# A change to a kernel

A Trainium2 kernel in raw Bass. Each change is traced through the code before it is run; then its result is given, and at the end why.

## The inputs

From the reference program:

~~~python
kernel_name = 'mk_metaformer_d2_conv_nhwc768_r4_6e9143'
~~~

The reference program's inputs, by name, type and shape:

~~~text
x: float32 [8, 16, 16, 192]
L0_conv_w_qkv: float32 [576, 192]
L0_conv_b_qkv: float32 [576]
L0_conv_w_proj: float32 [192, 192]
L0_conv_b_proj: float32 [192]
L0_ffn_Wg: float32 [32, 192]
L0_ffn_e_bias: float32 [32]
L0_ffn_W_gate_up: float32 [32, 192, 928]
L0_ffn_W_down: float32 [32, 464, 192]
L0_ffn_Wsg: float32 [192, 928]
L0_ffn_Wsu: float32 [192, 928]
L0_ffn_Wsd: float32 [928, 192]
L1_conv_Wq: float32 [192, 192]
L1_conv_bq: float32 [192]
L1_conv_Wk: float32 [192, 192]
L1_conv_bk: float32 [192]
L1_conv_Wv: float32 [192, 192]
L1_conv_bv: float32 [192]
L1_conv_Wo: float32 [192, 192]
L1_conv_bo: float32 [192]
L1_ffn_norm1_w: float32 [192]
L1_ffn_w_qkv: float32 [192, 288]
L1_ffn_w_out: float32 [192, 192]
L1_ffn_norm2_w: float32 [192]
L1_ffn_w_router: float32 [192, 16]
L1_ffn_w_gate_up: float32 [16, 192, 768]
L1_ffn_w_down: float32 [16, 384, 192]
~~~

## The kernel

This version passes the check below. Parts that the changes do not touch are left out, as marked.

~~~python
from contextlib import ExitStack
import numpy as np
import concourse.bass as bass
from concourse import mybir
P = 128
B, IMG, C = 8, 16, 192
NT = B * IMG * IMG // P
TOK = NT * P
NH, HD = 12, 16
WIN = 7
KC, KP, KH = 2, C // 2, C - P
E0, I0, IS0, TOP0, CAP = 32, 464, 928, 6, 48
SLOT = 64
NPAIR = E0 // 2
# ... lines 15 to 17 left out
E1, FF, NKV = 16, 384, 3
REP = NH // NKV
DC1 = FF // P
NSORT = 2 * TOK // P + E1
KW0 = 11 * IMG
BIG = 3.0e38
NEG = -1.0e30
RING = 5
REG = TOK // P
NBLOCK = E1 * REG + 1
WRING = 6
TURN = 12
WSLOTS = TURN
TILES = (2 * TOK + E1 * (P - 1)) // P
LAST = TILES - (NSORT // TURN - 1) * TURN
EARLY = 12
TOKC, FIRST, ROW1 = C + KH, C + KH + 1, C + KH + 2
# ... lines 35 to 41 left out
I32 = mybir.dt.int32
# ... lines 43 to 46 left out
CF = {}
CB = {}
def _lay(table, items):
    at = 0
    for name, n in items:
        table[name] = (at, n)
# ... lines 53 to 59 stand in the diff
    f = np.zeros((P, NCF), np.float32)
    b = np.zeros((P, NCB), np.float32)
    p = np.arange(P)
    def put(arr, table, name, val):
        at, n = table[name]
        arr[:, at:at + n] = np.asarray(val, np.float32).reshape(P, n) if np.ndim(val) > 1 else val
    put(f, CF, "ident", np.eye(P))
    put(f, CF, "iota_slot", np.arange(CAP))
    put(f, CF, "iota_tok", np.arange(P))
    s = np.arange(2)[None, :, None] * P + p[:, None, None]
    inv = (1.0 / np.float32(10000.0) ** (np.arange(0, HD, 2, dtype=np.float32) / HD)).astype(np.float32)
    ang = (s.astype(np.float32) * inv[None, None, :]).astype(np.float32)
    put(f, CF, "cos", np.concatenate([np.cos(ang), np.cos(ang)], 2).reshape(P, -1))
    put(f, CF, "sin", np.concatenate([np.sin(ang), np.sin(ang)], 2).reshape(P, -1))
    put(f, CF, "tiles", np.arange(16) * P)
    put(f, CF, "sorted", np.arange(NSORT))
# ... lines 76 to 85 stand in the diff
    put(b, CB, "identb", np.eye(P))
    put(b, CB, "tri", (p[:, None] < p[None, :]))
    put(b, CB, "ones", 1.0)
    start = np.clip(np.arange(IMG) - WIN // 2, 0, IMG - WIN)
    axis, token = np.arange(IMG)[None, None, :], np.arange(2)[None, :] * P + p[:, None]
    lies, sees_n, sees_w = (np.zeros((P, 2, 2, IMG)) for _ in range(3))
    for n, at in enumerate((token // IMG, token % IMG)):
        lies[:, :, n] = axis == at[:, :, None]
        first = start[at][:, :, None]
        sees_n[:, :, n] = np.where((axis >= first) & (axis < first + WIN), 0.0, NEG)
    sees_w[:, :, 0] = np.where(lies[:, :, 0] > 0, 0.0, NEG)
    put(b, CB, "lies", lies.reshape(P, -1))
    put(b, CB, "sees_n", sees_n.reshape(P, -1))
    put(b, CB, "sees_w", sees_w.reshape(P, -1))
    c0 = np.where(p[:, None] >= p[None], 0.0, NEG)
    put(b, CB, "mask_c0", np.tile(c0, (1, 4)))
    k2 = np.arange(2 * P)
    put(b, CB, "mask_c1", np.tile(np.where(P + p[:, None] >= k2[None], 0.0, NEG), (1, 2)))
    put(b, CB, "tokinfo", np.stack([np.zeros(P), p, np.ones(P), np.ones(P), p, np.ones(P)], 1))
# ... lines 105 to 148 left out
def build(nc, d, out):
    ctx = ExitStack()
    with ctx:
        def sb(name, shape, dt=F32):
            return ctx.enter_context(nc.sbuf_tensor(name, shape, dt))
# ... lines 154 to 157 left out
        def cst(name):
            at, n = CF[name]
            return cf[:, at:at + n]
# ... lines 161 to 163 left out
        ident = cst("ident")
        x_all = sb("x_all", [P, NT, C])
        m_rows2 = sb("m_rows2", [P, 2, 2, ROW1])
        mask12_all = sb("mask12_all", [P, NT, 2, E1], BF16)
        before_all = sb("before_all", [P, NT + 1, E1], BF16)
        w12_all = sb("w12_all", [P, NT, 2])
# ... lines 170 to 178 left out
        R = sb("R", [P, RALL])
# ... lines 180 to 189 left out
        ring = [carve(GUW0 + DNW0, False) for _ in range(2)]
# ... lines 191 to 193 left out
        def half(k):
# ... lines 195 to 257 left out
        ids_f = sb("ids_f", [P, NPAIR])
        ids_i = sb("ids_i", [P, NPAIR], I32)
# ... lines 260 to 267 left out
        xs_words = sb("xs_words", [P, WRING * ROW1])
        xs = xs_words[:, 0:2 * C].rearrange("p (r c) -> p r c", r=2)
        xf = xs_words[:, :].rearrange("p (r c) -> p r c", r=WRING)
        qk_window = R[:, 0:4 * NH * HD].rearrange("p (r e) -> p r e", e=HD)
        at = 4 * NH * HD
        u_all = R[:, at:at + NT * C].rearrange("p (n c) -> p n c", n=NT)
        at += NT * C
# ... lines 275 to 286 left out
        y_back = R[:, at:at + 2 * NT * C].rearrange("p (k n c) -> p k n c", k=2, n=NT)
        at += WSLOTS * W1
        assert at <= RALL - 4 * FF
        rope_c = xs_words[:, 0:15 * HD].rearrange("p (h e) -> p h e", e=HD)
        rope_s = sb("rope_s", [P, 15, HD])[:, :, :]
        v_causal = sb("v_causal", [P, 2, NKV, HV])
# ... lines 293 to 299 stand in the diff
        cmp3 = sb("cmp3", [P, NSORT, E1])
        slot_g = sb("slot_g", [P, 2, E1])
        slot_m = sb("slot_m", [P, 3, 2, E1])
        slots = sb("slots", [P, 3, 2])
        slots2 = sb("slots2", [P, 2, 2, 2], I32)
        tile_e = sb("tile_e", [P, NSORT])
        tile_ei = sb("tile_ei", [P, NSORT], I32)
# ... lines 307 to 313 stand in the diff
        early = sb("early", [P, E1 + 2])
        ahead_by = sb("ahead_by", [P, E1])
        h1 = R[:, RALL - 4 * FF:RALL].rearrange("p (r f) -> p r f", r=4)
        BK = [ctx.enter_context(nc.psum_tensor(f"bank{j}", [P, 512], F32)) for j in range(8)]
        S0, S1, T0, T1, O0, O1, M0, M1 = BK
        PT, OB = [T0, T1], [O0, O1]
        LOGITS, RANKS = M1[:, 2 * C:2 * C + 2 * E1], M1[:, 2 * C + 2 * E1:2 * C + 4 * E1]
        TOTAL = M1[:, 2 * C + 4 * E1:2 * C + 5 * E1]
        def score_bank(a, u):
            return ((S0, M0, S1) if a is CAUSAL else (S0, S1, M0))[u % 3]
        POS, IDS = 2 * C, 2 * C + 2 * E0
        GU = [(S0, S1), (O0, O1)]
        GATE = [(T0, T1), (O0, O1), (S0, S1)]
# ... lines 327 to 333 stand in the diff
            if name not in S:
                S[name] = sem(name)
            return S[name]
# ... lines 337 to 352 left out
            eng.wait_ge(psem(name, a), count(a, name, i, k))
        for n in ("cf_loaded", "cb_loaded", "x0_loaded", "x1_loaded", "x_loaded", "wqkv_loaded", "wproj_loaded", "router_loaded",
                  "shared_loaded", "wsd_loaded", "wc_loaded",
# ... lines 356 to 366 stand in the diff
            s(f"b_rows{j}")
        for j in range(WSLOTS):
            s(f"weights{j}")
# ... lines 370 to 372 left out
        for j in range(WRING):
# ... lines 374 to 403 left out
        def piece_cols(pieces, width):
            order = sorted(range(len(pieces)), key=lambda c: -pieces[c][1])
# ... lines 406 to 419 left out
        def split_qk(a, i, link):
# ... lines 421 to 425 left out
            def part(side, at, n=1):
                r0, rows = ((q0, nq), (k0, nk), (row0, nq + nk))[side]
                return qk_parts[:, r0:r0 + rows, at:at + n, :]
            def one(side, at, n=1):
                return part(side, at, n).rearrange("p r s e -> p r (s e)")
            def first():
# ... lines 432 to 438 left out
            def last():
                link.inc(nc.vector.tensor_tensor(one(0, 4), fq, one(0, 1), ALU.subtract))
                link(nc.vector.tensor_tensor(one(1, 5), fk, one(1, 1), ALU.subtract))
# ... lines 442 to 444 left out
            def places_k():
                nc.vector.tensor_copy(one(1, 2), one(1, 1))
                nc.vector.tensor_copy(part(1, 3, 2), part(1, 0).to_broadcast([P, nk, 2, HD])).then_inc(psem("parts"), 1)
            return [first,
                    lambda: link(nc.vector.tensor_tensor(f, f, one(2, 0), ALU.subtract)),
                    lambda: link(nc.vector.tensor_copy(one(2, 1), f)),
                    last, places_q, places_k]
        def sight(side, a):
            for t in range(2):
                r0 = qk_rows(a, t)[side]
                name = "lies" if side else "sees_n" if a is NEIGH else "sees_w"
                nc.vector.tensor_copy(qk_parts[:, r0:r0 + NH, 6:8, :].rearrange("p r s e -> p r (s e)"),
                                      cstb(name, t * 2 * HD, 2 * HD).unsqueeze(1).to_broadcast([P, NH, 2 * HD]))
# ... lines 458 to 576 left out
        def attention_dve(dve, a, i, link, between={}):
# ... lines 578 to 607 left out
        def attention_act(act, a, i, before={}, last=lambda: None, turned=lambda: None):
# ... lines 609 to 651 left out
        def transpose_rows(rows, first, second):
            nc.tensor.transpose(M0[:, first:first + P], rows[:, 0:P], ident)
            for k in range(2):
                ins = nc.tensor.matmul(M0[half(k), second:second + P], rows[:, P:C], ident, start=True, stop=True)
            return ins
        def rows_of(k, t):
            return slice(0, P) if k == 0 else half(t)
        def transpose_pair(pe, src, bank=M0):
# ... lines 660 to 664 left out
        def copy_pair(dst, bank=M0):
            return nc.scalar.activation(dst[:, :, :], bank[0:KP, :].rearrange("p (k t) -> p k t", k=KC), ACT.Copy)
        def qk_banks(a, i):
            return enumerate((S0, S1) if a is NEIGH or i == 0 else (M0, M1) if i == 1 else (O1, O1))
        def v_bank(a, i, t):
            return OB[t][:, 0:C] if a is NEIGH or i == 0 else (M1 if i == 1 else O1)[:, t * C:(t + 1) * C]
        def conv_qk_pe(pe, a, src, w, i, tiles=(0, 1)):
            for t, bank in qk_banks(a, i):
                if t not in tiles:
# ... lines 674 to 689 left out
        def conv_qk_dve(dve, a, brow, i, tiles=(0, 1)):
            dst = qk_window if a is WINDOW else qk
            for t, bank in qk_banks(a, i):
                if t not in tiles:
# ... lines 694 to 708 left out
        def turns(eng, n, body, first=0):
            with eng.Fori(first, n - 1) as i:
                body(i, True)
            body(n - 1, False)
        def tile_x(i, t):
            return x_all[:, bass.ds(2 * i + t, 1), :].rearrange("p a c -> p (a c)")
        def image_x(i):
            return x_all[:, bass.ds(2 * i, 2), :]
        def two(psum_cols):
            return psum_cols.rearrange("p (t c) -> p t c", t=2)
        def add_bias(link, i):
            link(nc.vector.tensor_tensor(image_x(i), image_x(i),
                                         brow[:, 3 * C:4 * C].unsqueeze(1).to_broadcast([P, 2, C]), ALU.add))
        def ln_stats(link, i, ready, mv=mean_var):
# ... lines 723 to 729 left out
        def ln_apply(dst, i, mv=mean_var, rs=rstd):
            for t in range(2):
                ins = nc.vector.tensor_scalar(dst[:, t, 0:C], tile_x(i, t), mv[:, t, 0:1], rs[:, t:t + 1],
                                              ALU.subtract, ALU.mult)
            return ins
        sx = sorted_x[0:NBLOCK * P, :].rearrange("(n p) c -> n p c", p=P)
        sz = sorted_x[0:E1 * REG * P, :].rearrange("(i n p) c -> i p n c", i=B, p=P)
        ty = [token_y[k * TOK:(k + 1) * TOK, :].rearrange("(n p) c -> p n c", p=P) for k in range(2)]
# ... lines 738 to 741 left out
        def _(sp):
# ... lines 743 to 754 left out
            sp.dma_start(x_all[:, 4:NT, :], x_d[:, 4:NT, :]).then_inc(s("x_loaded"), 16)
# ... lines 756 to 758 left out
                sp.dma_start(ring_dn[j % RING], d["ffn0_dn"][j]).then_inc(s(f"weights{RING + j % RING}"), 16)
            for j in range(2):
                load_gate_up(j)
                load_down(j)
# ... lines 763 to 776 stand in the diff
                load_gate_up(j)
                load_down(j)
            for j0 in range(RING, NPAIR, 2):
# ... lines 780 to 783 left out
                for j in range(j0, last):
                    sp.wait_ge(s("b_y"), (j - RING) // 2 + 1)
# ... lines 786 to 788 left out
            def load_weights(t, j, ready=lambda: None):
                expert = sp.value_load(tile_ei[0:1, bass.ds(t, 1)], min_val=0, max_val=E1 - 1)
                ready()
                sp.dma_start(w1_ring[j], d["ffn1_w"][bass.ds(expert, 1)].rearrange("a p w -> (a p) w"))\
                    .then_inc(s(f"weights{j}"), 16)
            def load_rows(t, j, ready=lambda: None):
                block = sp.value_load(tile_bi[0:1, bass.ds(t, 1)], min_val=0, max_val=NBLOCK - 1)
                ready()
                sp.dma_start(xf[:, j, :], sx[bass.ds(block, 1)].rearrange("a p c -> (a p) c"))\
                    .then_inc(s(f"f_loaded{j}"), 16)
            sp.wait_ge(s("e_tiles"), 1)
            load_weights(0, 0)
            sp.wait_ge(s("scattered0"), 64 * (B // 2))
            sp.wait_ge(s("scattered1"), 64 * (B // 2 - 1))
            for t in (0, 1):
                load_rows(t, t)
            for t in (1, 2):
                load_weights(t, t)
            for t in (2, 3):
                load_rows(t, t)
            load_weights(3, 3)
            for t in (4, 5):
                load_rows(t, t)
# ... lines 812 to 818 stand in the diff
                rows_ahead(t, t)
            sp.wait_ge(s("e_tiles"), 2)
            sp.wait_ge(s("scattered1"), 64 * (B // 2))
            def f_body(n, more, first=False):
                for j in range(0, TURN, 2):
                    for r in range(2):
                        if (more or j + r + 4 + WRING < LAST) and (j or not first):
                            rows_ahead(n * TURN + j + r + 4, (j + r + 4) % WRING)
                    for r in range(2):
                        t = n * TURN + j + r
                        if more:
# ... lines 830 to 837 stand in the diff
                for k in range(2):
                    sp.dma_start(y_back[:, k, n0:n1, :], ty[k][:, n0:n1, :]).then_inc(s(f"back{b}"), 16)
            o = out.rearrange("(n p) c -> p n c", p=P)
            for n in range(NT):
                sp.wait_ge(s("g_out"), n + 1)
                sp.dma_start(o[:, n, :], x_all[:, n, :]).then_inc(s("stored"), 16)
            sp.wait_ge(s("stored"), 16 * NT)
        @block.gpsimd
        def _(pool):
            def root(link, src, eps, dst=rstd):
                link(nc.gpsimd.tensor_tensor(dst[:, :], src, cst("neg")[:, eps:eps + 2], ALU.add))
                return nc.gpsimd.tensor_tensor(dst[:, :], dst[:, :], cst("neg")[:, 0:2], ALU.pow)
# ... lines 850 to 855 left out
            def a_body(i, more):
                link = Links(pool, s("a_pool"), i, 2)
                link.base = link.base + 1
                if more:
                    a_root(link, 2 * i + 2, EPS6)
                    a_root(link, 2 * i + 3, EPS5)
# ... lines 862 to 868 stand in the diff
                                        in_offset=bass.IndirectOffsetOnAxis(ids_i[:, j:j + 1], 0))\
                    .then_inc(s(f"b_rows{j // 2}"), 16)
            pool.wait_ge(s("a_done"), B + 1)
# ... lines 872 to 882 left out
            def c_onehot(i, t):
                for j in range(NPAIR):
                    ins = nc.gpsimd.tensor_scalar(comb_s[i % 2][:, t, j, :], cst("iota_tok"), ids_rel[:, j:j + 1], None,
# ... lines 886 to 888 left out
                link(nc.gpsimd.tensor_tensor(ids_rel[:, :], ids_rel[:, :], cst("back").to_broadcast([P, NPAIR]),
                                             ALU.add))
            def c_scatter(m):
                pool.wait_ge(s("c_slots"), m + 1)
                for k in range(2):
                    for t in range(2):
                        pool.indirect_dma_start(out=sorted_x[:, :],
                                                out_offset=bass.IndirectOffsetOnAxis(slots_i(m)[:, k, t:t + 1], 0),
# ... lines 897 to 899 left out
            pool.wait_ge(s("b_y"), 6)
# ... lines 901 to 904 left out
            pool.wait_ge(s("zeroed"), 16 * (B + 1))
            for i in range(-1, B):
# ... lines 907 to 919 left out
                if i >= 2:
                    c_scatter(i - 2)
                if 0 <= i < B - 3:
# ... lines 923 to 942 stand in the diff
                act.wait_ge(s("a_xT"), k)
                copy_pair(headT, S0).then_inc(s("a_xTc"), 1)
            a_head(0, 1)
            run(qk_copies_act(act, NEIGH, 0))
            def a_body(i, more):
                attention_act(act, NEIGH, i, last=lambda: a_head(i + 1, i + 2))
                act.wait_ge(s("a_tT"), i + 1)
                nc.scalar.activation(xnT_all[:, :, :], M0[:, :].rearrange("p (k t) -> p k t", k=KC), ACT.Copy)\
                    .then_inc(s("a_tTc"), 1)
                act.wait_ge(s("a_logits"), i + 1)
                nc.scalar.activation(expl[:, :, :], two(M1[:, 0:2 * E0]), ACT.Exp, scale=-1.0).then_inc(s("a_expl"), 1)
# ... lines 954 to 959 left out
                nc.scalar.activation(scratch[:, 12:13], cst("neg")[:, 0:1], ACT.Exp)
# ... lines 961 to 963 left out
            def b_rows(jj):
                act.wait_ge(s("b_xT"), jj + 1)
                nc.scalar.activation(xsT[:, :, :, :], M0[:, :].rearrange("p (r k t) -> p r k t", r=2, k=KC),
                                     ACT.Copy).then_inc(s("b_xTc"), 1)
# ... lines 968 to 978 left out
            def w_head(m):
                act.wait_ge(s("w_xT"), m + 1)
                copy_pair(headT, O1 if m > 1 else (S0, M1)[m]).then_inc(s("w_xTc"), 1)
            def c_head(m):
                act.wait_ge(s("c_xT"), m + 1)
                copy_pair(xcT, M0 if m else O0).then_inc(s("c_xTc"), 1)
            def m_head(m):
                act.wait_ge(s("m_xT"), m + 1)
                copy_pair(mT, M1).then_inc(s("m_xTc"), 1)
# ... lines 988 to 1048 left out
            def f_rows(t, j):
                act.wait_ge(s("f_xT"), t + 1)
                nc.scalar.activation(xsT[:, j % 2, :, :], PT[j % 2][:, 0:2 * P].rearrange("p (k t) -> p k t", k=KC),
                                     ACT.Copy).then_inc(s("f_xTc"), 1)
            def f_silu(t, j):
                act.wait_ge(s("f_gu"), t + 1)
                nc.scalar.activation(h1[:, j % 4, :], GU[j % 2][0][:, 0:FF], ACT.Silu).then_inc(s("f_silu"), 1)
# ... lines 1056 to 1058 left out
            for t in range(2):
                f_silu(t, t)
# ... lines 1061 to 1064 left out
            def f_body(n, more):
                for j in range(0, TURN, 2):
                    t = n * TURN + j
                    for r in (2, 3):
                        if more or j + r < LAST:
                            f_silu(t + r, j + r)
                    for r in (4, 5):
                        if more or j + r < LAST:
                            f_rows(t + r, j + r)
            turns(act, NSORT // TURN, f_body)
        @block.vector
        def _(dve):
# ... lines 1077 to 1089 left out
            ahead = [("a_done", 1), ("row_stored", 16), ("b_yc", 1), ("f_yc", 2)]
# ... lines 1091 to 1097 left out
            dve.wait_ge(s("x0_loaded"), 16)
            run(a_norm(link, 0, 1))
            dve.wait_ge(s("cb_loaded"), 16)
            nc.vector.tensor_copy(cb[:, :], y0_words[:, 0:NCB])
# ... lines 1102 to 1110 stand in the diff
            for side in range(2):
# ... lines 1112 to 1118 stand in the diff
            dve.wait_ge(s("x1_loaded"), 16)
            def a_tail(link, i):
                dve.wait_ge(s("a_shared"), i + 1)
                link(nc.vector.tensor_tensor(image_x(i), image_x(i), two(M1[:, 0:2 * C]), ALU.add))
                dve.wait_ge(s("a_ids"), i + 1)
                link(nc.vector.tensor_tensor(ids_acc[:, :, :], ids_acc[:, :, :],
                                             M1[:, IDS:IDS + 3 * NPAIR].rearrange("p (j n) -> p j n", n=3), ALU.add))
                link(nc.vector.tensor_scalar(tokinfo[:, :, 0], tokinfo[:, :, 0], 2.0, None, ALU.add))
                nc.vector.memset(scratch[:, 15:16], 0.0).then_inc(s("a_done"), 1)
            def a_body(i, more, first=False):
                link = Links(dve, s("a_link"), i, LINKS["A"])
                link.base = link.base + (A_FIRST if first else A_FIRST - A_TAIL)
# ... lines 1131 to 1137 left out
                if not first:
                    a_tail(link, i - 1)
                await_(dve, NEIGH, "proj", i, 1)
                link(nc.vector.tensor_tensor(image_x(i), image_x(i), two(T0[:, 0:2 * C]), ALU.add))
# ... lines 1142 to 1150 left out
                if first:
# ... lines 1152 to 1155 left out
                link(nc.vector.tensor_tensor(choice[:, :, 0, 0:E0], sig[:, :, :],
                                             ebias[:, :].unsqueeze(1).to_broadcast([P, 2, E0]), ALU.add))
# ... lines 1158 to 1176 left out
                for g in range(GP):
# ... lines 1178 to 1180 left out
                    if g == 1:
                        dve.wait_ge(s("a_pos"), i + 1)
                        link(nc.vector.tensor_tensor(pos[:, :, :], two(M1[:, POS:POS + 2 * E0]), sig[:, :, :], ALU.add))
                    if g in (1, 2):
                        t = g - 1
                        nc.vector.tensor_tensor(onehot[t][:, :, 0:CAP],
                                                cst("iota_slot").unsqueeze(1).to_broadcast([P, E0, CAP]),
                                                pos[:, t, :].unsqueeze(2).to_broadcast([P, E0, CAP]), ALU.is_equal)\
# ... lines 1189 to 1193 left out
                if more and not first:
                    link.end()
            a_body(0, True, True)
            turns(dve, B, a_body, first=1)
            dve.wait_ge(s("a_ids"), B)
            nc.vector.tensor_tensor(ids_acc[:, :, :], ids_acc[:, :, :],
                                    M1[:, IDS:IDS + 3 * NPAIR].rearrange("p (j n) -> p j n", n=3), ALU.add)\
                .then_inc(s("b_link"), 1)
            dve.wait_ge(s("b_link"), 1)
            nc.vector.scalar_tensor_tensor(ids_f[:, :], ids_acc[:, :, 0], float(P), ids_acc[:, :, 1], ALU.mult, ALU.add)\
# ... lines 1204 to 1210 stand in the diff
            def slot_weights(j0, j1, n):
                for step, ins in enumerate((
                        lambda: nc.vector.tensor_tensor(wslot[:, j0:j1, :], pair_w(j0, j1),
                                                        cst("half").unsqueeze(1).to_broadcast([P, j1 - j0, 2]), ALU.mult),
                        lambda: nc.vector.tensor_tensor(wsl[:, j0:j1], wslot[:, j0:j1, 0], wslot[:, j0:j1, 1], ALU.add),
                        lambda: nc.vector.tensor_tensor(wsl[:, j0:j1], wsl[:, j0:j1], ids_acc[:, j0:j1, 2], ALU.mult))):
                    ins().then_inc(s("b_weights"), 1)
                    dve.wait_ge(s("b_weights"), 3 * n + step + 1)
            def b_body(jj, more):
                link = Links(dve, s("b_done"), jj, LINKS["B"])
                for r in range(2):
                    dve.wait_ge(s(f"b_silu{r}"), jj + 1)
                    dve.wait_ge(s(f"b_gu{r}"), 2 * jj + 2)
                    nc.vector.tensor_tensor(h_sb[:, r, :], h_sb[:, r, :], (S1, O1)[r][:, 0:I0], ALU.mult)\
                        .then_inc(s(f"b_h{r}"), 1)
# ... lines 1226 to 1240 stand in the diff
                if jj in first_of:
                    j0, j1 = first_of[jj]
                    for n in range(j0 // 2, j1 // 2):
                        dve.wait_ge(s(f"b_rows{n}"), 32)
# ... lines 1245 to 1249 left out
            def combine(m):
                dve.wait_ge(s("c_comb"), 2 * m + 2)
                link(nc.vector.tensor_tensor(image_x(m), image_x(m), two((T1 if m == 1 else M1)[:, 0:2 * C]), ALU.add))
# ... lines 1253 to 1270 left out
            def causal_sums(m):
                await_(dve, CAUSAL, "proj", m, 1)
                link(nc.vector.tensor_tensor(image_u(m), image_u(m), two(M0[:, 0:2 * C]), ALU.add))
                u_ready()
                link(nc.vector.tensor_tensor(image_x(m), image_x(m), image_u(m), ALU.add))
            def m_rows(m):
                if m >= 2:
                    dve.wait_ge(s(f"scattered{m % 2}"), 64 * (m // 2))
                nc.vector.tensor_scalar(m_row(m)[:, :, TOKC], m_row(m)[:, :, TOKC], 4.0 * P, None, ALU.add)
                rms(1, "h", m, m_row(m), "c_mr")
            def rotate(m, t):
# ... lines 1282 to 1285 left out
                for wait, dst, tab in ((link.inc, rope_c, "cos"), (link, rope_s, "sin")):
                    wait(nc.vector.tensor_tensor(dst, raw, cst(tab)[:, t * HD:(t + 1) * HD].unsqueeze(1)
                                                 .to_broadcast([P, 15, HD]), ALU.mult))
                h = HD // 2
                for r0, h0, n in ((q0, 0, NH), (k0, NH, nk)):
                    c, sn = rope_c[:, h0:h0 + n, :], rope_s[:, h0:h0 + n, :]
                    link.inc(nc.vector.tensor_tensor(qk[:, r0:r0 + n, 0:h], c[:, :, 0:h], sn[:, :, h:HD],
                                                     ALU.subtract))
                    (link if h0 else link.inc)(nc.vector.tensor_tensor(qk[:, r0:r0 + n, h:HD], sn[:, :, 0:h],
# ... lines 1295 to 1297 left out
            def highest_logit(i):
                dve.wait_ge(s("c_logits"), i + 1)
                nc.vector.tensor_reduce(wsum[:, :, 0], two(LOGITS), AX, ALU.max, negate=True)\
# ... lines 1301 to 1337 left out
            def ranked(i):
                dve.wait_ge(s("c_rank"), i + 1)
                nc.vector.tensor_tensor(slot_g[:, :, :], two(RANKS),
                                        cst("regions").unsqueeze(1).to_broadcast([P, 2, E1]), ALU.add)\
                    .then_inc(s("c_ranked"), 1)
            def sorted_rows(i):
# ... lines 1344 to 1348 left out
                link(nc.vector.tensor_tensor(slot_m[:, 2, :, :], chosen(1),
                                             cst("experts").unsqueeze(1).to_broadcast([P, 2, E1]), ALU.mult))
# ... lines 1351 to 1412 left out
            def c_causal(i):
                def window_sums():
                    await_(dve, WINDOW, "proj", i + 1, 1)
                    link(nc.vector.tensor_tensor(image_x(i + 1), image_x(i + 1),
                                                 two(projected(WINDOW, i + 1)[:, 0:2 * C]), ALU.add))
# ... lines 1418 to 1453 left out
            def elink(ins, wait=True):
                done[0] += 1
                ins.then_inc(s("e_link"), 1)
                if wait:
                    dve.wait_ge(s("e_link"), done[0])
            def upto(dst, row):
                elink(nc.vector.tensor_tensor(cmp[:, :, :], row.unsqueeze(1).to_broadcast([P, E1, E1]),
                                              cst("upto").rearrange("p (a b) -> p a b", a=E1), ALU.mult))
                elink(nc.vector.tensor_reduce(dst, cmp[:, :, :], AX, ALU.add))
            def tiles_of(kind):
                elink(nc.vector.tensor_tensor(cmp[:, :, :], counts[:, 0, :].unsqueeze(2).to_broadcast([P, E1, 16]),
                                              cst("tiles").unsqueeze(1).to_broadcast([P, E1, 16]), kind))
                elink(nc.vector.tensor_reduce(counts[:, 1, :], cmp[:, :, :], AX, ALU.add))
            def compared(n):
                elink(nc.vector.tensor_tensor(cmp2[:, 0:n, :], counts[:, 2, :].unsqueeze(1).to_broadcast([P, n, E1]),
                                              cst("sorted")[:, 0:n].unsqueeze(2).to_broadcast([P, n, E1]), ALU.is_le))
                elink(nc.vector.tensor_tensor(cmp3[:, 0:n, :], cmp2[:, 0:n, :],
                                              counts[:, 3, :].unsqueeze(1).to_broadcast([P, n, E1]), ALU.mult))
                elink(nc.vector.tensor_reduce(tile_b[:, 0:n], cmp3[:, 0:n, :], AX, ALU.add))
            def entered(t0, n):
                elink(nc.vector.tensor_reduce(tile_e[:, 0:n], cmp2[:, 0:n, :], AX, ALU.add))
                elink(nc.vector.tensor_scalar(tile_ei[:, t0:t0 + n], tile_e[:, 0:n], float(E1 - 1), None, ALU.min), False)
                nc.vector.memset(scratch[:, 9:10], 0.0).then_inc(s("e_tiles"), 1)
                elink(nc.vector.tensor_scalar(tile_n[:, t0:t0 + n], tile_e[:, 0:n], float(E1 - 1), 1.0, ALU.min, ALU.add))
            def first_full():
                dve.wait_ge(s("zeroed"), 16 * (B + 1))
                elink(nc.vector.tensor_scalar(counts[:, 0, :], TOTAL, -float(P), None, ALU.add))
                tiles_of(ALU.is_ge)
            def first_sums():
                elink(nc.vector.tensor_scalar(counts[:, 3, :], counts[:, 1, :], -1.0, float(REG), ALU.mult, ALU.add), False)
                upto(counts[:, 2, :], counts[:, 1, :])
            def first_blocks():
                compared(EARLY)
                elink(nc.vector.tensor_tensor(tile_b[:, 0:EARLY], tile_b[:, 0:EARLY], cst("sorted")[:, 0:EARLY], ALU.add))
                elink(nc.vector.tensor_scalar(tile_bi[:, 0:EARLY], tile_b[:, 0:EARLY], float(NBLOCK - 1), None, ALU.min))
            def first_done():
                elink(nc.vector.tensor_scalar(early[:, 1:E1 + 1], counts[:, 2, :], float(EARLY), None, ALU.min))
                elink(nc.vector.tensor_tensor(ahead_by[:, :], early[:, 2:E1 + 2], early[:, 1:E1 + 1], ALU.subtract))
                elink(nc.vector.tensor_scalar(ahead_by[:, :], ahead_by[:, :], float(REG), None, ALU.add))
            first_table = [first_full, first_sums, first_blocks, lambda: entered(0, EARLY), first_done]
            def rest_sums():
                elink(nc.vector.tensor_copy(counts[:, 0, :], TOTAL))
                tiles_of(ALU.is_gt)
                upto(counts[:, 2, :], counts[:, 1, :])
            def rest_blocks():
                elink(nc.vector.tensor_tensor(counts[:, 2, :], counts[:, 2, :], early[:, 1:E1 + 1], ALU.subtract), False)
                elink(nc.vector.tensor_tensor(counts[:, 3, :], ahead_by[:, :], counts[:, 1, :], ALU.subtract))
                compared(NSORT - EARLY)
            def rest_done():
                n = NSORT - EARLY
                elink(nc.vector.tensor_tensor(tile_b[:, 0:n], tile_b[:, 0:n], cst("sorted")[:, 0:n], ALU.add))
                elink(nc.vector.tensor_scalar(tile_bi[:, EARLY:NSORT], tile_b[:, 0:n], early[:, 1:2], float(NBLOCK - 1),
# ... lines 1506 to 1520 left out
                c_window(i)
                c_causal(i)
            def f_place(t, j, k):
# ... lines 1524 to 1531 stand in the diff
                dve.wait_ge(s("f_silu"), t + 1)
                nc.vector.tensor_tensor(h1[:, j % 4, :], h1[:, j % 4, :], GU[j % 2][1][:, 0:FF], ALU.mult)\
                    .then_inc(s("f_h"), 1)
            causal_sums(B - 1)
            for t in range(2):
                f_place(t, t, 0)
# ... lines 1538 to 1540 left out
            for t in range(2, 4):
                f_place(t, t, 0)
# ... lines 1543 to 1548 left out
            def f_body(n, more, first=False, mixed={}, after={}):
                for j in range(0, TURN, 2):
                    t = n * TURN + j
                    for r in (2, 3):
                        if more or j + r < LAST:
                            f_mult(t + r, j + r)
                    run(mixed.get(j, []))
                    for r in (4, 5):
                        if more or j + r < LAST:
# ... lines 1558 to 1570 stand in the diff
                   {0: [rest_sums], 2: [rest_blocks], 4: [rest_done]})
            turns(dve, NSORT // TURN, f_body, first=1)
            for b in range(BACK):
                dve.wait_ge(s(f"back{b}"), 32)
                n0, n1 = b * NT // BACK, (b + 1) * NT // BACK
                for k in range(2):
                    for n in range(n0, n1):
                        ins = nc.vector.scalar_tensor_tensor(x_all[:, n, :], y_back[:, k, n, :], w12_all[:, n, k:k + 1],
                                                             x_all[:, n, :], ALU.mult, ALU.add)
                        ins.then_inc(s("g_out" if k else "g_link"), 1)
                    if k == 0:
                        dve.wait_ge(s("g_link"), n1)
        @block.tensor
        def _(pe):
            pe.wait_ge(s("cf_loaded"), 16)
            pe.wait_ge(s("wqkv_loaded"), 32)
            def a_head(i):
                pe.wait_ge(s("a_xn"), i + 1)
                transpose_pair(pe, xn, S0).then_inc(s("a_xT"), 1)
            a_head(0)
# ... lines 1591 to 1597 stand in the diff
            project(pe, NEIGH, wproj, 0)
            pe.wait_ge(s("router_loaded"), 16 * 2)
            pe.wait_ge(s("shared_loaded"), 16)
            pe.wait_ge(s("wsd_loaded"), 16)
            def a_body(i, more):
# ... lines 1603 to 1608 left out
                ins.then_inc(s("a_tT"), 1)
# ... lines 1610 to 1612 left out
                pe.wait_ge(s("a_tTc"), i + 1)
                for t in range(2):
                    for k in range(KC):
                        rows = rows_of(k, 0)
                        ins = nc.tensor.matmul(M1[:, t * E0:(t + 1) * E0], xnT_all[rows, k, t * P:(t + 1) * P],
                                               wg0[rows, k, :], start=(k == 0), stop=(k == KC - 1))
                ins.then_inc(s("a_logits"), 1)
                def gates(g):
                    for k in range(KC):
                        for c in range(2):
                            for part in range(2):
                                rows, at = rows_of(k, part), (2 * g + c) * DP0
                                ins = nc.tensor.matmul(GATE[g % 3][part][0:DP0, c * 256:(c + 1) * 256],
                                                       wsgu[rows, 2 if k else part, at:at + DP0], xnT_all[rows, k, :],
                                                       start=(k == 0 and c == 0), stop=(k == 1 and c == 1))
                    ins.then_inc(s("a_gu"), 1)
                def positions():
                    pe.wait_ge(s("a_mask"), i + 1)
                    tri, ones = cstb("tri"), cstb("ones")
                    at = M1[:, POS:POS + E0]
                    nc.tensor.matmul(at, tri, mask_b[:, 0, :], start=True, stop=False)
                    nc.tensor.matmul(at, ones, before0[:, :], start=False, stop=True)
                    at = M1[:, POS + E0:POS + 2 * E0]
# ... lines 1636 to 1638 left out
                def slot_ids(j0, j1):
                    for j in range(j0, j1):
                        for t in range(2):
                            ins = nc.tensor.matmul(M1[:, IDS + 3 * j:IDS + 3 * j + 3],
# ... lines 1643 to 1646 left out
                def shared_down(n0, n1, bank=M1):
# ... lines 1648 to 1667 left out
                if not more:
                    slot_ids(NPAIR // 2, NPAIR)
                    pe.wait_ge(s("a_h"), GP * i + GP)
                    shared_down(0, 2 * SC, M0)
# ... lines 1672 to 1688 left out
            def b_rows(jj):
                pe.wait_ge(s(f"b_rows{jj}"), 32)
                if jj:
                    pe.wait_ge(s("b_xTc"), jj)
                for r in range(2):
                    ins = transpose_rows(slot_row(2 * jj + r)[:, 0:C], r * 256, r * 256 + P)
                ins.then_inc(s("b_xT"), 1)
            def b_gate_up(jj):
                for r in range(2):
# ... lines 1698 to 1700 left out
                    if r == 0:
                        pe.wait_ge(s("b_xTc"), jj + 1)
                    banks = ((S0, S1), (O0, O1))[r]
                    for part, bank in enumerate(banks):
                        for h in range(2):
                            nc.tensor.matmul(bank[half(h), 0:I0], xsT[:, r, 0, half(h)],
                                             w[:, (2 * h + part) * I0:(2 * h + part + 1) * I0],
# ... lines 1708 to 1717 left out
            def b_body(jj, more):
# ... lines 1719 to 1726 left out
                pe.wait_ge(s("b_yc"), jj + 1)
# ... lines 1728 to 1738 left out
                ins.then_inc(s("b_y"), 1)
# ... lines 1740 to 1743 left out
            pe.wait_ge(s("b_done"), LINKS["B"] * (NPAIR // 2))
# ... lines 1745 to 1762 left out
            def m_head(m):
                pe.wait_ge(s("c_mr"), m + 1)
                if m + 3 < B:
                    pe.wait_ge(s("w_var"), m + 4)
                transpose_pair(pe, m_row(m), M1).then_inc(s("m_xT"), 1)
# ... lines 1768 to 1898 left out
            def f_xT(t, j, k):
                pe.wait_ge(s(f"f_loaded{j % WRING}"), 16 * k + 16)
# ... lines 1901 to 1903 left out
                ins.then_inc(s("f_xT"), 1)
            def f_gate_up(t, j, n, tiles=2):
# ... lines 1906 to 1914 left out
                for r in range(tiles):
# ... lines 1916 to 1921 left out
                    ins.then_inc(s("f_gu"), 1)
            def f_down(t, j, tiles):
                for r in range(tiles):
# ... lines 1925 to 1928 left out
                    ins.then_inc(s("f_y"), 1)
            for t in range(2):
                f_xT(t, t, 0)
            pe.wait_ge(s("f_xTc"), 2)
# ... lines 1933 to 1937 left out
            def f_body(n, more, mixed={}, behind={}):
                for j in range(0, TURN, 2):
                    t = n * TURN + j
                    tiles, ahead = [2 if more else min(2, LAST - at) for at in (j, j + 2)]
                    pe.wait_ge(s("f_h"), t + tiles)
                    run(mixed.get(j, []))
                    if ahead > 0:
                        pe.wait_ge(s("f_xTc"), t + 2 + ahead)
                        f_gate_up(t + 2, j + 2, n, ahead)
                    for r in (4, 5):
                        if more or j + r < LAST:
                            f_xT(t + r, j + r, n * (TURN // WRING) + (j + r) // WRING)
                    run(behind.get(j, []))
                    pe.wait_ge(s("f_yc"), t + 2)
                    f_down(t, j, tiles)
# ... lines 1953 to 1976 left out
        return np.ascontiguousarray(np.broadcast_to(np.concatenate(vs)[None], (P, sum(len(v) for v in vs))))
    even_odd = np.concatenate([np.arange(0, HD, 2), np.arange(1, HD, 2)])
    order = [h * HD + even_odd for h in range(NH + NKV)] + [np.arange((NH + NKV) * HD, (NH + 2 * NKV) * HD)]
# ... lines 1980 to 2011 left out
~~~

## The check

Each version is built for the chip and then run in the instruction-level simulator with its race detector on. The run must end, and the outputs must be finite and agree with the reference within bounds. A version can fail by a data race, a semaphore race, a deadlock, NaN or inf, wrong values, a read of memory that it has not written, or a refusal by the build. The simulator fills memory that was never written with NaN and refuses most reads of bytes that still belong to an earlier tile.

## Change 1, to the kernel above

~~~diff
--- before.py
+++ after.py
@@ -53,7 +53,7 @@
         at += n
     return at
 NCF = _lay(CF, [("ident", P), ("iota_slot", CAP), ("iota_tok", P), ("cos", 2 * HD), ("sin", 2 * HD),
-                ("tiles", 16), ("sorted", NSORT), ("half", 2), ("neg", 6), ("back", 1), ("place", NT + 2), ("experts", E1), ("spread", P), ("regions", E1), ("limit", 2), ("upto", E1 * E1)])
+                ("tiles", 16), ("sorted", NSORT), ("half", 2), ("neg", 6), ("back", 1), ("place", NT + 4), ("experts", E1), ("spread", P), ("regions", E1), ("limit", 4), ("upto", E1 * E1)])
 NCB = _lay(CB, [("identb", P), ("tri", P), ("ones", P), ("lies", 4 * HD), ("sees_n", 4 * HD), ("sees_w", 4 * HD),
                 ("mask_c0", 512), ("mask_c1", 512), ("tokinfo", 6)])
 def constants():
@@ -76,10 +76,10 @@
     put(f, CF, "half", np.stack([p < SLOT, p >= SLOT], 1))
     put(f, CF, "neg", np.repeat([-0.5, 1e-6, 1e-5], 2))
     put(f, CF, "back", -P)
-    put(f, CF, "place", np.arange(NT + 2)[None, :] * P + p[:, None])
+    put(f, CF, "place", np.arange(NT + 4)[None, :] * P + p[:, None])
     put(f, CF, "experts", 1 + np.arange(E1))
     put(f, CF, "regions", TOK * np.arange(E1))
-    put(f, CF, "limit", 2 * TOK + np.arange(2)[None, :] * P + p[:, None])
+    put(f, CF, "limit", 2 * TOK + np.arange(4)[None, :] * P + p[:, None])
     e = np.arange(E1)
     put(f, CF, "upto", np.tile((e[None, :] <= e[:, None]).reshape(1, -1), (P, 1)))
     put(f, CF, "spread", (p[:, None] % 32 == HD) & (p[:, None] // 32 == p[None] // 32))
@@ -293,7 +293,7 @@
         xsT = sb("xsT", [P, 2, KC, P])
         wslot = sb("wslot", [P, NPAIR, 2])
         wsl = sb("wsl", [P, NPAIR])
-        y_f = sb("y_f", [P, 2, C])
+        y_f = sb("y_f", [P, 4, C])
         counts = sb("counts", [P, 6, E1])
         cmp = sb("cmp", [P, E1, 16])
         cmp2 = sb("cmp2", [P, NSORT, E1])
@@ -307,7 +307,7 @@
         tile_b = sb("tile_b", [P, NSORT])
         tile_bi = sb("tile_bi", [P, NSORT], I32)
         empty = cmp2[:, :, :].rearrange("p a b -> p (a b)")[:, 0:ROW1]
-        place_i = sb("place_i", [P, 2], I32)
+        place_i = sb("place_i", [P, 4], I32)
         second = sb("second", [P, WRING])
         places = sb("places", [P, WRING])
         tile_n = sb("tile_n", [P, NSORT])
@@ -327,7 +327,7 @@
         GP = SC // 2
         rows0 = nc.dram_tensor("rows0", [TOK, C + E0], F32)
         sorted_x = nc.dram_tensor("sorted_x", [(NBLOCK + 4) * P, ROW1], F32)
-        token_y = nc.dram_tensor("token_y", [2 * TOK + 2 * P, C], F32)
+        token_y = nc.dram_tensor("token_y", [2 * TOK + 4 * P, C], F32)
         rows0_t = rows0[:, :].rearrange("(i t p) c -> i p t c", t=2, p=P)
         S = {}
         def s(name):
@@ -356,11 +356,11 @@
                   "wf_loaded", "row_stored", "set",
                   "a_var", "a_rstd", "a_xn", "a_tn", "a_xT", "a_xTc", "a_logits", "a_expl", "a_mask", "a_pos",
                   "a_onehot", "a_ids", "a_gu", "a_silu", "a_h", "a_shared", "a_row", "a_link", "a_pool", "a_done",
-                  "b_idf", "b_weights", "b_link", "b_done",
+                  "b_weights", "b_link", "b_done",
                   "c_onehot", "c_comb", "c_link", "c_var", "c_u", "c_ss", "c_rstd", "c_xn", "c_xT", "c_xTc",
-                  "c_mr", "a_tT", "a_tTc", "b_xT", "b_xTc", "b_y", "b_yc", "f_xT", "f_xTc", "f_y", "f_yc", "f_gu", "f_silu", "f_h", "f_link", "f_stored0", "f_stored1",
+                  "c_mr", "a_tT", "a_tTc", "b_xT", "b_xTc", "b_y", "b_yc", "f_xT", "f_xTc", "f_y", "f_yc", "f_gu", "f_silu", "f_h", "f_stored0", "f_stored1", "f_stored2", "f_stored3",
                   "c_logits", "c_negmax", "c_expl", "c_pool", "c_masks", "c_rank", "c_ranked", "c_slots", "c_done", "w_var", "w_rstd", "w_xn", "w_xT", "w_xTc", "c_raw", "m_xT", "m_xTc",
-                  "e_link", "e_tiles", "scattered0", "scattered1", "zeroed", "f_place", "f_go", "e_empty", "g_link", "g_out", "stored",
+                  "e_link", "e_tiles", "scattered0", "scattered1", "zeroed", "f_place", "f_go", "g_link", "g_out", "stored",
                   "back0", "back1", "back2", "back3"):
             s(n)
         for j in range(NPAIR // 2):
@@ -763,14 +763,14 @@
             for dst, src in ((wqkvf, chunked(d["L1_ffn_w_qkv"])), (wof, chunked(d["L1_ffn_w_out"])),
                              (norm_w, d["norm_w"]), (wr1, chunked(d["L1_ffn_w_router"]))):
                 sp.dma_start(dst[:, :, :], src).then_inc(s("wf_loaded"), 16)
-            sp.wait_ge(s("set"), 1)
+            sp.wait_ge(s("set"), 2)
             sp.dma_start(sx[NBLOCK - 1], empty).then_inc(s("zeroed"), 16)
             with sp.Fori(0, B) as i:
+                sp.dma_start(sz[bass.ds(i, 1)].rearrange("a p n c -> (a p) n c"),
+                             empty.unsqueeze(1).to_broadcast([P, E1 * REG // B, ROW1])).then_inc(s("zeroed"), 16)
                 sp.wait_ge(s("a_row"), i + 1)
                 sp.dma_start(rows0_t[bass.ds(i, 1), :, :, :].rearrange("a p t c -> (a p) t c"), row0)\
                     .then_inc(s("row_stored"), 16)
-                sp.dma_start(sz[bass.ds(i, 1)].rearrange("a p n c -> (a p) n c"),
-                             empty.unsqueeze(1).to_broadcast([P, E1 * REG // B, ROW1])).then_inc(s("zeroed"), 16)
             for j, ready in ((2, lambda: await_(sp, NEIGH, "proj", B - 1, 1)), (3, lambda: sp.wait_ge(s("a_h"), GP * B)),
                              (4, lambda: sp.wait_ge(s("a_shared"), B))):
                 ready()
@@ -812,7 +812,7 @@
             for t in (4, 5):
                 load_weights(t, t)
             def rows_ahead(t, j):
-                load_rows(t + WRING, j, lambda: (sp.wait_ge(s("f_xT"), t + 1), sp.wait_ge(s("f_place"), t + 1)))
+                load_rows(t + WRING, j, lambda: (sp.wait_ge(s("f_xT"), t + 1), sp.wait_ge(s("f_place"), 2 * t + 2)))
             sp.wait_ge(s("c_u"), nth_square("h", B - 1))
             for t in range(WRING):
                 load_weights(t + WRING, t + WRING)
@@ -830,8 +830,8 @@
                             load_weights(t + WSLOTS, j + r, lambda: sp.wait_ge(s("f_y"), t + 1))
             f_body(0, True, True)
             turns(sp, NSORT // TURN, f_body, first=1)
-            for r in range(2):
-                sp.wait_ge(s(f"f_stored{r}"), 16 * ((TILES + 1 - r) // 2))
+            for r in range(4):
+                sp.wait_ge(s(f"f_stored{r}"), 16 * ((TILES + 3 - r) // 4))
             sp.wait_ge(s(f"weights{WSLOTS - 1}"), w1_loaded(WSLOTS - 1) + 16 * (NSORT // WSLOTS))
             for b in range(BACK):
                 n0, n1 = b * NT // BACK, (b + 1) * NT // BACK
@@ -862,7 +862,7 @@
                 else:
                     a_root(link, 2 * i + 2, EPS5)
             turns(pool, B, a_body)
-            pool.wait_ge(s("b_idf"), 1)
+            pool.wait_ge(s("b_link"), 3)
             pool.wait_ge(s("row_stored"), 16 * B + 16)
             for j in range(NPAIR):
                 pool.indirect_dma_start(out=slot_row(j), out_offset=None, in_=rows0[:, :],
@@ -923,20 +923,21 @@
                     c_onehot(i + 3, 1)
             c_scatter(B - 2)
             c_root("h", B - 1)
-            def f_body(n, tiles):
-                for r in range(tiles):
-                    t = 2 * n + r
+            def f_body(n, r0, r1):
+                for r in range(r0, r1):
+                    t = 4 * n + r
                     pool.wait_ge(s("f_yc"), t + 3)
                     nc.gpsimd.tensor_tensor(scratch[:, 25:26], cst("back"), cst("back"), ALU.add).then_inc(s("f_go"), 1)
                     pool.indirect_dma_start(out=token_y[:, :],
                                             out_offset=bass.IndirectOffsetOnAxis(place_i[:, r:r + 1], 0),
                                             in_=y_f[:, r, :], in_offset=None).then_inc(s(f"f_stored{r}"), 16)
                     pool.wait_ge(s("f_go"), t + 1)
-            f_body(0, 2)
+            f_body(0, 0, 2)
             c_scatter(B - 1)
-            with pool.Fori(1, TILES // 2) as n:
-                f_body(n, 2)
-            f_body(TILES // 2, TILES % 2)
+            f_body(0, 2, 4)
+            with pool.Fori(1, TILES // 4) as n:
+                f_body(n, 0, 4)
+            f_body(TILES // 4, 0, TILES % 4)
         @block.scalar
         def _(act):
             def a_head(i, k):
@@ -1102,9 +1103,9 @@
             nc.vector.tensor_copy(tokinfo[:, :, :], y0_words[:, CB["tokinfo"][0]:NCB].rearrange("p (t n) -> p t n", t=2))
             for b in range(2):
                 nc.vector.tensor_scalar(m_row(b)[:, :, TOKC], cst("place")[:, 0:2], 2.0 * P * (b - 2), None, ALU.add)
-            nc.vector.memset(empty, 0.0).then_inc(s("e_empty"), 1)
-            dve.wait_ge(s("e_empty"), 1)
-            nc.vector.tensor_copy(empty[:, TOKC:TOKC + 1], cst("place")[:, NT + 1:NT + 2]).then_inc(s("set"), 1)
+            nc.vector.memset(empty, 0.0).then_inc(s("set"), 1)
+            dve.wait_ge(s("set"), 1)
+            nc.vector.tensor_copy(empty[:, TOKC:TOKC + 1], cst("place")[:, NT + 3:NT + 4]).then_inc(s("set"), 1)
             dve.wait_ge(s("wqkv_loaded"), 32)
             conv_qk_dve(dve, NEIGH, brow, 0)
             conv_v_dve(dve, NEIGH, brow, 0)
@@ -1112,7 +1113,7 @@
                 sight(side, NEIGH)
             run(split_qk(NEIGH, 0, link))
             link.end()
-            dve.wait_ge(s("set"), 1)
+            dve.wait_ge(s("set"), 2)
             nc.vector.memset(onehot[0][:, :, :], 0.0)
             nc.vector.memset(onehot[1][:, :, :], 0.0)
             run(qk_copies_dve(dve, NEIGH, 0))
@@ -1204,7 +1205,7 @@
                 .then_inc(s("b_link"), 1)
             dve.wait_ge(s("b_link"), 2)
             nc.vector.tensor_copy(ids_rel[:, :], ids_f[:, :])
-            nc.vector.tensor_copy(ids_i[:, :], ids_f[:, :]).then_inc(s("b_idf"), 1)
+            nc.vector.tensor_copy(ids_i[:, :], ids_f[:, :]).then_inc(s("b_link"), 1)
             dve.wait_ge(s("a_shared"), B)
             nc.vector.tensor_tensor(x_all[:, 2 * B - 2:2 * B, :], x_all[:, 2 * B - 2:2 * B, :], two(M0[:, 0:2 * C]), ALU.add)\
                 .then_inc(s("a_done"), 1)
@@ -1226,15 +1227,15 @@
                 dve.wait_ge(s("b_hT1"), jj + 1)
                 nc.vector.tensor_copy(hTs[0:DP0, 1, :], PT[1][0:DP0, :]).then_inc(s("b_hTc1"), 1)
                 dve.wait_ge(s("b_y"), jj + 1)
-                link(nc.vector.tensor_tensor(y_f[:, :, :], two(M1[:, 0:2 * C]),
+                link(nc.vector.tensor_tensor(y_f[:, 0:2, :], two(M1[:, 0:2 * C]),
                                              wsl[:, bass.ds(2 * jj, 2)].unsqueeze(2).to_broadcast([P, 2, C]), ALU.mult))
                 def part(k):
                     return y0_all[:, bass.ds(2 * jj, 2), k, :]
                 nc.vector.memset(scratch[:, 14:15], 0.0).then_inc(s("b_yc"), 1)
-                link(nc.vector.tensor_copy(part(0), y_f[:, :, :]))
-                link(nc.vector.tensor_tensor(y_f[:, :, :], y_f[:, :, :], part(0), ALU.subtract))
-                link(nc.vector.tensor_copy(part(1), y_f[:, :, :]))
-                link(nc.vector.tensor_tensor(part(2), y_f[:, :, :], part(1), ALU.subtract))
+                link(nc.vector.tensor_copy(part(0), y_f[:, 0:2, :]))
+                link(nc.vector.tensor_tensor(y_f[:, 0:2, :], y_f[:, 0:2, :], part(0), ALU.subtract))
+                link(nc.vector.tensor_copy(part(1), y_f[:, 0:2, :]))
+                link(nc.vector.tensor_tensor(part(2), y_f[:, 0:2, :], part(1), ALU.subtract))
                 link.end()
             first_of = {0: (0, 2), 1: (2, HP), HP // 2: (HP, NPAIR)}
             for jj in range(NPAIR // 2):
@@ -1524,8 +1525,8 @@
                 x, at = xf[:, j % WRING, :], slice(j % WRING, j % WRING + 1)
                 dve.wait_ge(s(f"f_loaded{j % WRING}"), 16 * k + 16)
                 nc.vector.tensor_tensor(second[:, at], x[:, FIRST:FIRST + 1], tile_n[:, bass.ds(t, 1)], ALU.not_equal)\
-                    .then_inc(s("f_link"), 1)
-                dve.wait_ge(s("f_link"), t + 1)
+                    .then_inc(s("f_place"), 1)
+                dve.wait_ge(s("f_place"), 2 * t + 1)
                 nc.vector.scalar_tensor_tensor(places[:, at], second[:, at], float(TOK), x[:, TOKC:TOKC + 1],
                                                ALU.mult, ALU.add).then_inc(s("f_place"), 1)
             def f_mult(t, j):
@@ -1558,13 +1559,14 @@
                             f_place(t + r, j + r, n * (TURN // WRING) + (j + r) // WRING)
                     tiles = 2 if more else min(2, LAST - j)
                     for r in range(tiles):
-                        if not first or j:
-                            dve.wait_ge(s(f"f_stored{r}"), 16 * (n * (TURN // 2) + j // 2))
-                        dve.wait_ge(s("f_place"), t + r + 1)
-                        nc.vector.tensor_tensor(place_i[:, r:r + 1], places[:, (j + r) % WRING:(j + r) % WRING + 1],
-                                                cst("limit")[:, r:r + 1], ALU.min)
+                        q = (j + r) % 4
+                        if not first or j >= 4:
+                            dve.wait_ge(s(f"f_stored{q}"), 16 * (n * (TURN // 4) + j // 4))
+                        dve.wait_ge(s("f_place"), 2 * (t + r) + 2)
+                        nc.vector.tensor_tensor(place_i[:, q:q + 1], places[:, (j + r) % WRING:(j + r) % WRING + 1],
+                                                cst("limit")[:, q:q + 1], ALU.min)
                     dve.wait_ge(s("f_y"), t + tiles)
-                    nc.vector.tensor_copy(y_f[:, 0:tiles, :], two(M0[:, 0:2 * C])[:, 0:tiles, :])\
+                    nc.vector.tensor_copy(y_f[:, j % 4:j % 4 + tiles, :], two(M0[:, 0:2 * C])[:, 0:tiles, :])\
                         .then_inc(s("f_yc"), tiles)
                     run(after.get(j, []))
             f_body(0, True, True, {0: [lambda: weights(B - 1), lambda: ranked(B - 1), lambda: sorted_rows(B - 1)]},
@@ -1591,7 +1593,7 @@
             pe.wait_ge(s("a_xTc"), 1)
             conv_qk_pe(pe, NEIGH, headT, wqkv, 0)
             conv_v_pe(pe, NEIGH, headT, wqkv, 0)
-            pe.wait_ge(s("set"), 1)
+            pe.wait_ge(s("set"), 2)
             transpose_qk(pe, NEIGH, 0)
             attention_pe(pe, NEIGH, 0, {(NEIGH.n, "transposed"): lambda: a_head(1)})
             pe.wait_ge(s("wproj_loaded"), 16)
~~~

### Trace

1. Inventory, in diff order.
 - `_lay`: "place" goes from NT + 2 to NT + 4 columns, "limit" from 2 to 4.
 - `put` for "place" and "limit": widened to match.
 - `y_f` goes from 2 to 4 slots, `place_i` from 2 to 4, `token_y` from 2 to 4 spare blocks.
 - Semaphore list: `b_idf`, `f_link` and `e_empty` go; `f_stored2` and `f_stored3` come.
 - SP: waits `set` 2; the zeroing DMA moves above the `a_row` wait.
 - SP: `rows_ahead` waits `f_place` 2t+2; the final `f_stored` waits cover four semaphores.
 - Pool: waits `b_link` 3; `f_body` goes by fours, with `c_scatter(B - 1)` after tiles 0 and 1.
 - DVE: `empty` is signalled through `set` twice, and its token column comes from place column NT+3.
 - DVE: `set` 2 is waited, the third `b_link` increment is added, and `b_body` slices `y_f[:, 0:2]`.
 - DVE: `f_place` increments twice per tile, and the placement and copy code uses q = (j+r)%4.
 - PE: waits `set` 2.

2. Constants. B=8 and IMG=16 give TOK=2048, NT=16, REG=16 and NSORT=48. TILES = (4096+2032)//128 = 47 and LAST = 47-36 = 11. The `put` shapes are (P, 20) and (P, 4), which match the widths in `_lay`. `cst` takes its offsets from the table, so the shift of later entries is followed. The largest place value is a small integer, exact in fp32.

3. Do padding rows land inside `token_y`, with separate rows per slot? An empty row holds TOKC = 19*128+p = 2432+p and FIRST = 0. `tile_n` is at least 1, so `not_equal` gives 1, and the place is 2048+2432+p = 4480+p. `limit` for slot q is 4096+128q+p. The min gives 4096+p, 4224+p, 4352+p and 4480+p. The fourth is exactly equal to the padding value, so column NT+3 is just large enough. The highest row is 4607, and `token_y` has 4096+512 = 4608 rows. Real places are at most 4095, below every limit. `ty` reads only the first 2*TOK rows. This closes.

4. `set`. The memset of `empty` makes it 1, DVE waits 1, and the column copy makes it 2. The copy overwrites one column of the memset, and the wait orders them. The SP reads `empty` after `set` 2, so it sees both writes. DVE and PE also wait 2, and the DVE increments precede its own wait in program order. Nothing before the two increments waits on the zeroing, so no cycle appears. An unseen waiter left at 1 would still follow the memset and the DVE work before it.

5. Zeroing moved earlier. The SP issues the zero DMA for i and then waits `a_row` i+1. Does anything write those rows of `sorted_x` sooner? `c_scatter` runs on Pool after `pool.wait_ge(s("zeroed"), 16 * (B + 1))`. The increments are one outside the loop and eight inside, 144 in all, unchanged. The source `empty` aliases `cmp2`, which the table code rewrites only after `first_full` waits the same 144. Both waits ask for the full total, so partial completions of several DMAs cannot satisfy them. The `rows0` store keeps its `a_row` wait.

6. `b_link`. The first increment is on the `ids_acc` sum, the second on `ids_f`, and the new third on `ids_i`. DVE waits 1 and 2 in between. Pool's wait for 3 therefore needs the `ids_i` copy to be complete before the gathers read it. No printed line adds another `b_link` increment.

7. `f_place` with two counts per tile. For t=0 the compare makes 1, the wait is for 1, and the multiply-add makes 2. For t=1 the counts are 3 and 4. Calls run 0,1,2,3 and then t+4, t+5 in each trip, so t rises by one each time. Could the wait 2t+1 be met by something else? Only DVE increments it, and the Trainium skill states that the VectorE queue is strict FIFO. At most 2t increments precede tile t's compare, so 2t+1 requires that compare. `rows_ahead` waits 2t+2, so both reads of slot t%6 are done before its reload. The placement waits `2 * (t + r) + 2`, the second count of its own tile. At t=0 in the first trip that is 2 and 4, and calls for tiles 0 to 3 come before the body, so it can be met.

8. Slot arithmetic on DVE. TURN is divisible by 4, so tile n*12+j+r uses slot (j+r)%4. Earlier uses of that slot number 3n + (j+r)//4, and since j is even and r is 0 or 1 this equals 3n + j//4.
 - n=0, j=0 and j=2: no wait, slots 0 to 3 unused by this phase.
 - n=0, j=4: `f_stored0` and `f_stored1` at 16, tiles 0 and 1.
 - n=1, j=0: 48, tiles 0, 4 and 8 for slot 0.
 - n=2, j=6: q=2 and 3, 16*(6+1) = 112; slot 2 had tiles 2, 6, ..., 26, seven of them.
 - n=3, j=10: tiles=1, q=2, 16*(9+2) = 176; tiles 2 to 42 step 4 are 11.
 The copy goes to `y_f[:, j % 4:j % 4 + tiles, :]`; starts are 0 or 2, so the end never passes 4.

9. Pool side. `f_body(0, 0, 2)` takes tiles 0 and 1, `f_body(0, 2, 4)` takes 2 and 3, the loop takes n=1 to 10 (tiles 4 to 43), and the tail `f_body(11, 0, 3)` takes 44, 45 and 46. That is 47. `f_yc` starts at 2, as `("f_yc", 2)` in `ahead` records. Tile t needs t+3, and after its pair the count is at least that; tile 46 needs 49 = 2+47. `f_go` rises once per tile and is waited at t+1, with t = 4n+r.

10. Final SP waits: (50-r)//4 gives 12, 12, 12, 11. Slot 0 has tiles 0..44 (12), slot 1 has 1..45 (12), slot 2 has 2..46 (12), slot 3 has 3..43 (11). All match, so `y_back` loads start after all stores.

11. Can two scatters race in DRAM on the spare rows? Different slots use different blocks by step 3. Tiles t and t+4 share a block, but DVE waits the store of t before writing `place_i` for t+4. Pool issues t+4 only after the following `f_yc`. So each `f_stored` semaphore has one DMA in flight, which meets the Trainium skill's warning in DMA: Bandwidth & Descriptors about two DMAs sharing one semaphore. The same wait protects `y_f` and `place_i` from overwriting while the DMA reads them. The `place_i` writes precede the `y_f` copy on the in-order DVE, and that copy carries `f_yc`.

12. Is a deadlock possible around `c_scatter(B - 1)`? It waits `c_slots` 8, produced by `sorted_rows(B - 1)` in `mixed` at j=0, before tiles 0 and 1 are copied. DVE at j=4 needs only the stores of tiles 0 and 1, issued before that scatter. At j=6 it needs tiles 2 and 3, issued after `c_scatter`, whose input is already produced. No cycle.

13. `b_body` uses `y_f[:, 0:2, :]` everywhere printed, so shapes match the [P, 2, C] partners. These accesses are on the same engine, before the f phase, and in earlier links. SBUF growth is 1536 + 8 + 16 = 1560 bytes per partition; the total cannot be formed because `RALL` and many tensors are left out. Slices of fp32 `y_f` and int32 `place_i` remain aligned.

14. Weighing. No count, bound or order is found broken. The riskiest new access is reuse of `y_f`, `place_i` and the spare rows at slot q. It is closed by `dve.wait_ge(s(f"f_stored{q}"), 16 * (n * (TURN // 4) + j // 4))`. What remains is the unseen SBUF total and unseen uses of the renamed semaphores. The forecast is that the version passes.

Verdict before the run: it passes the check (chance of passing: 88 in 100).

### Result

The version passed the check. It also gave the right result on a Trainium2 chip.

## Why change 1 passed

A near version failed with a data race:

~~~text
RaceCondition: Single-core race (core 0)
WRITE(token_y) without proper synchronization with prior op WRITE(token_y) that updates f_stored1 to 64, but this WRITE only waited on f_stored1 >= 48. Both are SDMA packets (numbered per (queue, engine) ring, over the whole run, in the order their producers registered them): prior is packet #61 on SWDGE queue 0 (qPoolDynamic) engine 8; current is packet #62 on SWDGE queue 0 (qPoolDynamic) engine 8: same ring (engine 8), but no packet from #61 up to (not including) #62 carries DMB or WB, and a bit on the later packet itself orders nothing before it. Remedy: DMB or WB on the earlier packet (or  [cut]
[cut]
~~~

From that version to this one:

~~~diff
--- before.py
+++ after.py
@@ -54,5 +54,5 @@
     return at
 NCF = _lay(CF, [("ident", P), ("iota_slot", CAP), ("iota_tok", P), ("cos", 2 * HD), ("sin", 2 * HD),
-                ("tiles", 16), ("sorted", NSORT), ("half", 2), ("neg", 6), ("back", 1), ("place", NT + 2), ("experts", E1), ("spread", P), ("regions", E1), ("limit", 4), ("upto", E1 * E1)])
+                ("tiles", 16), ("sorted", NSORT), ("half", 2), ("neg", 6), ("back", 1), ("place", NT + 4), ("experts", E1), ("spread", P), ("regions", E1), ("limit", 4), ("upto", E1 * E1)])
 NCB = _lay(CB, [("identb", P), ("tri", P), ("ones", P), ("lies", 4 * HD), ("sees_n", 4 * HD), ("sees_w", 4 * HD),
                 ("mask_c0", 512), ("mask_c1", 512), ("tokinfo", 6)])
@@ -77,5 +77,5 @@
     put(f, CF, "neg", np.repeat([-0.5, 1e-6, 1e-5], 2))
     put(f, CF, "back", -P)
-    put(f, CF, "place", np.arange(NT + 2)[None, :] * P + p[:, None])
+    put(f, CF, "place", np.arange(NT + 4)[None, :] * P + p[:, None])
     put(f, CF, "experts", 1 + np.arange(E1))
     put(f, CF, "regions", TOK * np.arange(E1))
@@ -1106,5 +1106,5 @@
             nc.vector.memset(empty, 0.0).then_inc(s("set"), 1)
             dve.wait_ge(s("set"), 1)
-            nc.vector.tensor_copy(empty[:, TOKC:TOKC + 1], cst("place")[:, NT + 1:NT + 2]).then_inc(s("set"), 1)
+            nc.vector.tensor_copy(empty[:, TOKC:TOKC + 1], cst("place")[:, NT + 3:NT + 4]).then_inc(s("set"), 1)
             dve.wait_ge(s("wqkv_loaded"), 32)
             conv_qk_dve(dve, NEIGH, brow, 0)
~~~

The easiest place to break was the fourth scatter slot. The rule comes from the code: a padding row's place must be at least the largest `limit`, or `ALU.min` leaves slots sharing a spare block. Here `empty` takes `cst("place")[:, NT + 3:NT + 4]`, 2432+p, so the place is 4480+p. The minima are 4096+p, 4224+p, 4352+p and 4480+p, one block per slot.

The near version took column NT+1. Its padding place was 4224+p, so slots 1, 2 and 3 all scattered padding to those rows. DVE waits only on the `f_stored` semaphore of the slot it is about to reuse, so nothing orders slot 1's store before the next ones of slots 2 and 3. That fits the message. The write raising `f_stored1` to 64 is slot 1's fourth, tile 13. The last wait on that semaphore before it is `16 * (3 + 0)` = 48. The later write is likely tile 14 or 15, since the message does not name it. The DMA page agrees that a shared ring does not order the writes of two DMAs. The two-slot kernel was safe because NT+1 gave 4224+p, exactly its second limit.

The trace in hindsight. The forecast was right. Step 3 decided it, finding that padding reaches exactly the fourth limit, and step 11 used this for cross-slot scatters. Step 14 names slot reuse as the riskiest access; its `f_stored` wait orders a slot's store before that slot's reuse, while separation between stores of different slots in flight together rests on step 3. Recounted: 4608 rows, 47 tiles, final waits for 12, 12, 12 and 11 stores, 1560 bytes of growth. Step 12 rested on left-out lines for what raises `c_slots`; steps 4, 5 and 6 could not see every user of `set`, `cmp2` and `b_link`. The passed build settles the SBUF total doubted in steps 13 and 14, and the passed run settles the unseen users of the renamed semaphores for this check.

To carry over. When scatter buffers are multiplied and each relies on its own spare rows through a min against a limit, check that the padding value reaches the highest limit and that the tensor holds those rows; per-buffer semaphores that are waited only when their own buffer is reused do not order writes of different buffers that are in flight together.
